# A change to a kernel

A Trainium2 kernel in raw Bass. Each change is traced through the code before it is run; then its result is given, and at the end why.

## The inputs

From the reference program:

~~~python
kernel_name = 'mk_seq_postln_d4_jaxref_r8_877a31'
~~~

The reference program's inputs, by name, type and shape:

~~~text
L0_attn_minibatch: float32 [2, 1024, 128]
L0_attn_Wq: float32 [128, 128]
L0_attn_bq: float32 [128]
L0_attn_Wk: float32 [128, 128]
L0_attn_bk: float32 [128]
L0_attn_Wv: float32 [128, 128]
L0_attn_bv: float32 [128]
L0_ffn_w_q: float32 [128, 2048]
L0_ffn_bn_gamma: float32 [2048]
L0_ffn_bn_beta: float32 [2048]
L0_ffn_keys: float32 [8, 32, 2, 128]
L0_ffn_down_embed: float32 [1024, 128]
L0_ffn_up_embed: float32 [1024, 128]
L1_attn_Wq: float32 [1024, 128]
L1_attn_Wk: float32 [256, 128]
L1_attn_Wv: float32 [256, 128]
L1_attn_Wo: float32 [128, 1024]
L1_ffn_sW1: float32 [1, 128, 512]
L1_ffn_sb1: float32 [1, 512]
L1_ffn_sW2: float32 [1, 512, 128]
L1_ffn_sb2: float32 [1, 128]
L1_ffn_rW1: float32 [15, 128, 256]
L1_ffn_rb1: float32 [15, 256]
L1_ffn_rW2: float32 [15, 256, 128]
L1_ffn_rb2: float32 [15, 128]
L1_ffn_gW: float32 [128, 15]
L1_ffn_gb: float32 [15]
L2_attn_Wq: float32 [128, 128]
L2_attn_Wk: float32 [128, 128]
L2_attn_Wv: float32 [128, 128]
L2_attn_Wo: float32 [128, 128]
L2_attn_Wf: float32 [128, 16]
L2_ffn_Wr: float32 [128, 8]
L2_ffn_Wg: float32 [8, 128, 256]
L2_ffn_Wu: float32 [8, 128, 256]
L2_ffn_Wd: float32 [8, 256, 128]
L2_ffn_Sg: float32 [128, 256]
L2_ffn_Su: float32 [128, 256]
L2_ffn_Sd: float32 [256, 128]
L3_attn_qkv_w: float32 [128, 384]
L3_attn_qkv_b: float32 [384]
L3_attn_proj_w: float32 [128, 128]
L3_attn_proj_b: float32 [128]
L3_ffn_gate_w1: float32 [128, 128]
L3_ffn_gate_b1: float32 [128]
L3_ffn_gate_w2: float32 [8, 128]
L3_ffn_gate_b2: float32 [8]
L3_ffn_W1: float32 [512, 128]
L3_ffn_b1: float32 [512]
L3_ffn_W2: float32 [128, 512]
L3_ffn_b2: float32 [128]
L3_ffn_TW1: float32 [8, 512, 128]
L3_ffn_Tb1: float32 [8, 512]
L3_ffn_TW2: float32 [8, 128, 512]
L3_ffn_Tb2: float32 [8, 128]
~~~

## The kernel

This version passes the check below. Parts that the changes do not touch are left out, as marked.

~~~python
from contextlib import ExitStack
import numpy as np
import concourse.bass as bass
from concourse import mybir
F32 = mybir.dt.float32
BF16 = mybir.dt.bfloat16
U32 = mybir.dt.uint32
ALU = mybir.AluOpType
ACT = mybir.ActivationFunctionType
AX = mybir.AxisListType
P = 128
NT = 16
NG = 4
GT = 4
# ... lines 15 to 18 left out
PH, PKEYS, PTOP = 8, 32, 8
PC = 2 * PH
NKV, HD = 4, 64
FH, FD = 16, 8
# ... lines 23 to 28 left out
    def take(self, *shape):
        n = int(np.prod(shape))
        ap = self.tensor[:, self.at:self.at + n]
        self.at += n
        assert self.at <= self.tensor.shape[1], (self.at, self.tensor.shape)
        if len(shape) == 2:
            ap = ap.rearrange("p (a b) -> p a b", a=shape[0])
        if len(shape) == 3:
            ap = ap.rearrange("p (a b c) -> p a b c", a=shape[0], b=shape[1])
        return ap
class Chain:
    def __init__(self, engine, semaphore):
        self.engine, self.semaphore, self.count = engine, semaphore, 0
    def link(self, ins):
        self.count += 1
        ins.then_inc(self.semaphore, 1)
        self.engine.wait_ge(self.semaphore, self.count)
def bc(ap, axis, n):
    a = ap.unsqueeze(axis)
    shape = list(a.shape)
    shape[axis] = n
    return a.broadcast_to(shape)
def flat(ap):
    return ap.rearrange("p a b -> p (a b)")
class Net:
    def __init__(self, nc, ctx, io):
        self.nc, self.ctx, self.io = nc, ctx, io
        self.signals = {}
        def sb(name, n):
            return ctx.enter_context(nc.sbuf_tensor(name, [P, n], F32))
        self.pairs = [ctx.enter_context(nc.psum_tensor(f"banks{2 * i}{2 * i + 1}", [P, 2 * GW], F32))
                      for i in range(4)]
        self.bank = [self.pairs[i // 2][:, (i % 2) * GW:(i % 2 + 1) * GW] for i in range(8)]
        self.xT = [sb("xT0", TOK), sb("xT1", TOK)]
# ... lines 63 to 68 left out
        self.late = Arena(sb("late_weights", LATE_COLS))
# ... lines 70 to 97 left out
    def norm_act(self, act, n):
        g = n % NG
        act.wait_ge(self["xT_in_psum"], n + 1)
        act.activation(self.xT[(n // NG + 1) % 2][:, g * GW:(g + 1) * GW], self.bank[3], ACT.Copy) \
           .then_inc(self["xT_done"], 1)
# ... lines 103 to 105 left out
    def norm_dve_y(self, dve, n, scalar=0.0, op=ALU.add, twice=False, bank=None):
        g = n % NG
        xT = self.xT[(n // NG) % 2][:, g * GW:(g + 1) * GW]
        out = self.bank[g % 2 if bank is None else bank]
        dve.wait_ge(self["out_ready"], n + 1)
        if twice:
            ins = dve.scalar_tensor_tensor(out=self.yT[:], in0=xT, scalar=2.0, in1=out, op0=ALU.mult, op1=ALU.add)
        else:
            ins = dve.scalar_tensor_tensor(out=self.yT[:], in0=out, scalar=scalar, in1=xT, op0=op, op1=ALU.add)
        ins.then_inc(self["y_ready"], 1)
# ... lines 116 to 118 left out
    def norm_dve_stats(self, dve, ch, n):
        dve.wait_ge(self["y_tokens"], n + 1)
        for k in range(GT):
            ins = dve.bn_stats(self.stats[:, k, :], self.bank[2][:, k * P:(k + 1) * P])
        ch.link(ins)
        for k in range(GT):
            ins = dve.bn_aggr(self.moments[:, k, :], self.stats[:, k, :])
        ch.link(ins)
        dve.tensor_scalar(self.var[:], self.moments[:, :, 1], LN_EPS, None, ALU.add).then_inc(self["variance"], 1)
    def norm_dve_apply(self, dve, n):
        g = n % NG
        dve.wait_ge(self["rstd_done"], n + 1)
        for k in range(GT):
            ins = dve.tensor_scalar(self.x[:, g * GT + k, :], self.bank[2][:, k * P:(k + 1) * P],
                                    self.moments[:, k, 0:1], self.rstd[:, k:k + 1], ALU.subtract, ALU.mult)
        ins.then_inc(self["normed"], 1)
# ... lines 135 to 141 left out
class QueryAttention:
    LAYER = 0
    def __init__(self, net):
        self.net = net
# ... lines 146 to 157 left out
    def pv_wait(self, eng, n):
        if n % 8 == 7:
            eng.wait_ge(self.net["out_ready"], 2 * (n // 8) + 2)
        else:
            eng.wait_ge(self.net["a0_pv_done"], n + 1 - n // 8)
    def pe(self, pe):
        net, bank = self.net, self.net.bank
        xT = net.xT[0]
        pe.wait_ge(net["w0_loaded"], 16 * 10)
        for i in range(2 * NG):
            if i >= 2:
                pe.wait_ge(net["a0_qk_copied"], i - 1)
            pe.matmul(bank[4 + i % 2], self.w[:, i // NG, :], xT[:, (i % NG) * GW:(i % NG + 1) * GW],
                      start=True, stop=True).then_inc(net["a0_qk_psum"], 1)
        for g in range(NG):
            if g >= 2:
                pe.wait_ge(net["a0_v_copied"], g - 1)
            for k in range(GT):
                t = g * GT + k
                mm = pe.matmul(bank[6 + g % 2][:, k * P:(k + 1) * P], xT[:, t * P:(t + 1) * P],
# ... lines 178 to 181 left out
        def scores(n):
# ... lines 183 to 185 left out
            for half in range(j // 4, 2):
                lo = max(P * j, GW * half)
                mm = pe.matmul(net.pairs[2 + n % 2][:, lo:GW * (half + 1)],
# ... lines 189 to 191 left out
        def values(n):
            b, j = divmod(n, 8)
            pe.wait_ge(net["a0_v_scaled"], n + 1)
            for half in range(j // 4, 2):
# ... lines 196 to 200 left out
                if j == 3 + 4 * half:
                    mm.then_inc(net["out_ready"], 1)
# ... lines 203 to 216 left out
    def act(self, act, ch):
        net = self.net
# ... lines 219 to 224 left out
        for n in range(NT):
# ... lines 226 to 229 left out
            act.activation(self.exp[:, n % 2, P * j:1024], net.pairs[2 + n % 2][:, P * j:1024], ACT.Exp,
                           bias=self.negmax[:, n:n + 1], accum_out=self.total[:, n:n + 1]) \
               .then_inc(net["a0_exp_done"], 1)
            if n in (8, 9):
                net.norm_act(act, n - 8)
        net.norm_act(act, 2)
        net.norm_act(act, 3)
    def dve(self, dve, ch):
        net = self.net
        dve.wait_ge(net["w0_loaded"], 16 * 10)
        for g in range(NG):
            dve.wait_ge(net["a0_v_psum"], g + 1)
            dve.tensor_tensor(out=self.v[:, g * GT:(g + 1) * GT, :],
                              in0=net.bank[6 + g % 2].rearrange("p (t d) -> p t d", t=GT),
                              in1=bc(self.bv, 1, GT), op=ALU.add).then_inc(net["a0_v_copied"], 1)
        def maxima(n):
            j = n % 8
            s = net.pairs[2 + n % 2]
# ... lines 248 to 271 left out
        net.norm_dve(dve, ch, 2, twice=True)
        net.norm_dve(dve, ch, 3, twice=True)
# ... lines 274 to 279 left out
class ProductKeys:
# ... lines 281 to 286 left out
        self.net = net
# ... lines 288 to 332 left out
    def pe(self, pe):
        net, bank, x = self.net, self.net.bank, self.net.x
        xT = net.xT[1]
# ... lines 336 to 362 left out
        mm.then_inc(net["p_m"], 1)
# ... lines 364 to 393 left out
        net = self.net
# ... lines 395 to 402 left out
    def sum_pe(self, pe, t, h):
        net, bank = self.net, self.net.bank
# ... lines 405 to 410 left out
        for c in range(8):
            mm = pe.matmul(net.pairs[3][:, c * P:(c + 1) * P], self.wgt[:, h % 2, c * P:(c + 1) * P],
# ... lines 413 to 417 left out
    def down_pe(self, pe, t, half):
        net = self.net
# ... lines 420 to 422 left out
        for c in range(4):
            mm = pe.matmul(net.bank[3][:, c * P:(c + 1) * P], self.down[:, (4 * half + c) * P:(4 * half + c + 1) * P],
                           net.xT[1][:, t * P:(t + 1) * P], start=True, stop=True)
        mm.then_inc(net["p_h"], 1)
    def out_pe(self, pe, g):
        net = self.net
# ... lines 429 to 432 left out
        mm.then_inc(net["out_ready"], 1)
    def sim_pe(self, pe, t):
        net = self.net
# ... lines 436 to 440 left out
    def rank_pe(self, pe, t, h):
        net = self.net
# ... lines 443 to 445 left out
        pair = net.pairs[(2, 0)[h % 2]]
# ... lines 447 to 450 left out
    def act(self, act, ch):
        net = self.net
        net.layer_start(act, 1)
        act.wait_ge(net["p_m"], 1)
# ... lines 455 to 462 left out
        for t in range(NT):
# ... lines 464 to 466 left out
            if k == 1 and g:
                net.norm_act(act, NG + g - 1)
# ... lines 469 to 478 left out
        net.norm_act(act, 2 * NG - 1)
    def turned_act(self, act, t):
        net = self.net
# ... lines 482 to 487 left out
        net = self.net
# ... lines 489 to 493 left out
        net = self.net
# ... lines 495 to 499 left out
    def dve(self, dve, ch):
        net, x = self.net, self.net.x
# ... lines 502 to 504 left out
        ch.link(dve.tensor_tensor(out=self.xc, in0=x, in1=bc(net.bank[4][:, 0:P], 1, NT), op=ALU.subtract))
        ch.link(dve.reduce_sum(self.meancol[:, 0:1], net.xT[1][:], AX.X))
        ch.link(dve.tensor_scalar(self.meancol[:, 1:2], self.meancol[:, 0:1], 1.0 / TOK, None, ALU.mult))
        dve.tensor_scalar(self.xcT, net.xT[1][:], self.meancol[:, 1:2], None, ALU.subtract) \
# ... lines 509 to 521 left out
        dve.tensor_tensor(out=self.ks, in0=self.keysT, in1=bc(self.scale[:, 1, :], 2, PKEYS), op=ALU.mult) \
# ... lines 523 to 530 left out
        for t in range(NT):
            g, k = divmod(t, GT)
            for h in range(PH):
# ... lines 534 to 546 left out
                dve.scalar_tensor_tensor(out=self.wgt[:, h % 2, :], in0=net.pairs[(2, 0)[h % 2]][:, :],
# ... lines 548 to 556 left out
    def gate_dve(self, dve, t):
        net = self.net
# ... lines 559 to 561 left out
        if k == 0 and g:
            dve.wait_ge(net["out_ready"], NG + g)
        dve.tensor_tensor(out=self.gw[:, :, k * P:(k + 1) * P],
                          in0=net.pairs[3][:, :].rearrange("p (c t) -> p c t", c=8),
                          in1=self.gelu, op=ALU.mult).then_inc(net["p_gw"], 1)
    def route(self, dve, ch, t, step):
        net = self.net
# ... lines 569 to 571 left out
        if step == 0:
            dve.wait_ge(net["p_sim_copied"], t + 1)
            for c in range(PC):
                ins = dve.max(self.top[:, c, :], sim[:, c, :])
            ch.link(ins)
# ... lines 577 to 580 left out
        elif step == 1:
            for c in range(PC):
                dve.max_index(self.idx[:, c * PTOP:(c + 1) * PTOP], self.top[:, c, :], sim[:, c, :])
            ch.link(dve.tensor_tensor(out=self.sums, in0=bc(self.top[:, 0:PH, :], 3, PTOP),
                                      in1=bc(self.top[:, PH:PC, :], 2, PTOP), op=ALU.add))
        elif step == 2:
            dve.tensor_copy(self.idxb, self.idx)
            for h in range(PH):
                ins = dve.max(self.best[:, h, :], self.sums[:, h, :, :].rearrange("p i j -> p (i j)"))
            ch.link(ins)
            for h in range(PH):
                ins = dve.match_replace(self.left[:, h, :, :].rearrange("p i j -> p (i j)"), self.best[:, h, :],
                                        self.sums[:, h, :, :].rearrange("p i j -> p (i j)"), NEG)
            ch.link(ins)
        elif step == 3:
# ... lines 596 to 598 left out
            ch.link(dve.tensor_tensor(out=self.prob, in0=bc(self.e8[:, 0:PH, :], 3, PTOP),
                                      in1=bc(self.e8[:, PH:PC, :], 2, PTOP), op=ALU.mult))
            dve.tensor_copy(self.coef[:, 0:PH, :], self.count)
            ch.link(dve.tensor_tensor(out=f(self.prob), in0=f(self.prob), in1=f(self.chosen), op=ALU.mult))
        elif step == 4:
# ... lines 604 to 609 left out
            dve.tensor_tensor(out=self.fx[:, t % 2, :].rearrange("p (h v) -> p h v", h=PH), in0=ed[:, 0:PH, :],
                              in1=bc(self.rz8, 2, PKEYS), op=ALU.mult).then_inc(net["p_factors"], 1)
        elif step == 5:
            idx = self.idxb.rearrange("p (c j) -> p c j", c=PC)
            for s in range(2):
                c = slice(s * PH, (s + 1) * PH)
                ins = dve.tensor_tensor(out=self.onehot[:, c], in0=bc(self.iota, 1, PH),
                                        in1=bc(idx[:, c, :], 2, PKEYS), op=ALU.is_equal)
            ch.link(ins)
        elif step == 6:
            for s in range(2):
                c = slice(s * PH, (s + 1) * PH)
                ins = dve.tensor_tensor(out=self.onehot[:, c], in0=self.onehot[:, c],
                                        in1=bc(self.coef[:, c, :], 2, PKEYS), op=ALU.mult)
            ch.link(ins)
# ... lines 625 to 633 left out
    def pool(self, pool, ch):
        net = self.net
# ... lines 636 to 638 left out
        for t in range(NT):
            pool.wait_ge(net["p_factors"], t + 1)
            for h in range(PH):
# ... lines 642 to 647 left out
                pool.tensor_tensor(out=e, in0=bc(fx[:, h, :], 2, PKEYS), in1=bc(ed[:, PH + h, :], 1, PKEYS),
# ... lines 649 to 651 left out
        net.norm_pool(pool, 2 * NG - 1)
class Lightning:
    LAYER = 2
    ORDER = (8, 9, 0, 1, 2, 3, 4, 5, 6, 7)
    def __init__(self, net):
        self.net = net
        w = net.late
        w.at = 0
        self.wq, self.wqr = w.take(8, P), w.take(8, P)
# ... lines 661 to 671 stand in the diff
        self.turned = a.take(2, GW)
        self.v, self.ktok = a.take(GT, 2 * P), a.take(GT, 2 * P)
        self.qd = a.take(2, 8, P)
        self.vd = a.take(2, 16, HD)
        self.s = a.take(2, GW)
        self.o = a.take(8, GW)
        self.state = a.take(2, 8, P)
    def pe(self, pe):
# ... lines 680 to 696 stand in the diff
                    net.norm_pe_back(pe, n - 1)
# ... lines 698 to 708 stand in the diff
                    o = k * 2 * P + pr * P
                    mm = pe.transpose(net.pairs[2][:, o:o + P], self.k[:, pr, k * P:(k + 1) * P], net.ident)
            mm.then_inc(net["l_kt"], 1)
            pe.wait_ge(net["l_vk_copied"], 2 * (g + 1))
            for k in range(GT):
                t = g * GT + k
                if t % 8 != 7:
                    self.added(pe, t)
                for kv in range(NKV):
                    i = t * NKV + kv
                    pr, half = divmod(kv, 2)
                    rows = slice(half * HD, half * HD + HD)
# ... lines 721 to 724 left out
                    pe.matmul(bank[4 + kv % 2], self.k[rows, pr, k * P:(k + 1) * P],
                              self.q[rows, pr * 4:pr * 4 + 4, k * P:(k + 1) * P], start=True, stop=True) \
                      .then_inc(net["l_scores"], 1)
                    if kv:
                        self.output(pe, t, kv - 1)
                self.output(pe, t, 3)
            pe.wait_ge(net["l_o_copied"], 8 * (g + 1))
            if n >= 2:
                pe.wait_ge(net["y_ready"], n - 1)
            for c in range(8):
                mm = pe.matmul(bank[g % 2], self.wo[:, c, :], self.o[:, c, :], start=(c == 0), stop=(c == 7))
            mm.then_inc(net["out_ready"], 1)
        net.norm_pe_back(pe, 3 * NG - 1)
        net.norm_pe_forth(pe, 3 * NG - 1)
    def added(self, pe, t):
        net = self.net
        pe.wait_ge(net["l_vd"], t + 1)
        if t:
            pe.wait_ge(net["l_state"], t - t // 8)
        pe.wait_ge(net["normed"], 2 * NG + t // GT)
        for kv in range(NKV):
            pr, half = divmod(kv, 2)
            mm = pe.matmul(net.bank[2][half * HD:half * HD + HD, pr * 256:pr * 256 + 256],
                           self.ktok[:, t % GT, kv * HD:(kv + 1) * HD],
                           self.vd[:, t % 2, kv * 4:kv * 4 + 4, :].rearrange("p a b -> p (a b)"),
                           start=True, stop=True)
        mm.then_inc(net["l_added"], 1)
    def output(self, pe, t, kv):
        net = self.net
        k = t % GT
        pr, half = divmod(kv, 2)
        rows = slice(half * HD, half * HD + HD)
        out = net.bank[6 + pr][rows, :]
        first = t % 8 == 0
        if t and half == 0:
            pe.wait_ge(net["l_o_copied"], 2 * (t - 1) + pr + 1)
        if not first:
            pe.wait_ge(net["l_qd"], t + 1)
            pe.wait_ge(net["l_state"], t - t // 8)
            for m in range(4 if half == 0 else 0):
                pe.matmul(net.bank[6 + pr][:, m * P:(m + 1) * P], self.state[:, t % 2, pr * 4 + m, :],
                          self.qd[:, t % 2, pr * 4 + m, :], start=(m == 0), stop=False, skip_group_check=True)
        pe.wait_ge(net["l_decayed"], t * NKV + kv + 1)
        mm = pe.matmul(out, self.v[:, k, kv * HD:(kv + 1) * HD], self.s[:, kv % 2, :], start=first, stop=True,
                       skip_group_check=True)
        mm.then_inc(net["l_out"], 1)
    def act(self, act, ch):
        net = self.net
        net.layer_start(act, 2)
# ... lines 774 to 783 stand in the diff
            for k in range(GT):
                t = g * GT + k
                for pr in range(2):
                    act.wait_ge(net["l_out"], t * NKV + 2 * pr + 2)
                    act.activation(self.o[:, pr * 4:pr * 4 + 4, k * P:(k + 1) * P],
                                   net.bank[6 + pr].rearrange("p (a b) -> p a b", a=4), ACT.Copy) \
                       .then_inc(net["l_o_copied"], 1)
        net.norm_act(act, 3 * NG - 1)
# ... lines 792 to 798 stand in the diff
            if g:
                net.norm_dve_y(dve, 2 * NG + g - 1)
            for p, c in enumerate(self.ORDER):
                if g and p == 1:
                    net.norm_dve_rest(dve, ch, 2 * NG + g - 1)
                i = 10 * g + p
                b = 4 + 2 * (p % 2)
                dve.wait_ge(net["l_qk"], i + 1)
                dst = self.q[:, c, :] if c < 8 else self.k[:, c - 8, :]
                dve.tensor_tensor(out=dst, in0=net.bank[b], in1=self.cos[:, pos:pos + GW], op=ALU.mult)
                if i >= 2:
                    dve.wait_ge(net["l_summed"], i - 1)
                dve.tensor_tensor(out=self.turned[:, p % 2, :], in0=net.bank[b + 1], in1=self.sin[:, pos:pos + GW],
                                  op=ALU.mult).then_inc(net["l_rotated"], 1)
            for k in range(GT):
# ... lines 814 to 816 left out
                for kv in range(NKV):
                    i = t * NKV + kv
                    dve.wait_ge(net["l_scores"], i + 1)
                    if i >= 2:
                        dve.wait_ge(net["l_out"], i - 1)
                    dve.tensor_tensor(out=self.s[:, kv % 2, :], in0=net.bank[4 + kv % 2],
                                      in1=self.decay[:, kv * 4:kv * 4 + 4, :].rearrange("p a b -> p (a b)"),
                                      op=ALU.mult).then_inc(net["l_decayed"], 1)
        net.norm_dve(dve, ch, 3 * NG - 1)
    def update(self, dve, ch, t):
        net = self.net
        old, new = self.state[:, t % 2, :, :], self.state[:, (t + 1) % 2, :, :]
        if t:
            dve.wait_ge(net["l_out"], t * NKV)
        if t % 8:
            dve.wait_ge(net["l_state"], t - t // 8)
            ch.link(dve.tensor_tensor(out=new, in0=old, in1=bc(self.blk, 2, P), op=ALU.mult))
        dve.wait_ge(net["l_added"], t + 1 - t // 8)
        added = net.bank[2].rearrange("p (c e) -> p c e", c=8)
        for half in range(2):
            r = slice(half * HD, half * HD + HD)
            block = new[r, :, half * HD:half * HD + HD]
            if t % 8:
                ins = dve.tensor_tensor(out=block, in0=block, in1=added[r], op=ALU.add)
            else:
                ins = dve.tensor_copy(block, added[r])
# ... lines 843 to 850 stand in the diff
                if g and p == 1:
                    net.norm_pool(pool, 2 * NG + g - 1)
                dst = self.q[:, c, :] if c < 8 else self.k[:, c - 8, :]
# ... lines 854 to 874 stand in the diff
        self.banks = banks
        self.wide = experts + 8 - keep
        a = arena
        self.logit = a.take(NT, 16)
        self.peak, self.total = a.take(NT), a.take(NT)
        self.weights = a.take(NT, 24)
        self.top, self.kept, self.left = a.take(NT, 8), a.take(NT, 8), a.take(NT, 24)
        self.gate = a.take(NT, 16)
        self.parts = a.take(NT * 24).bitcast(BF16).rearrange("p (t s e) -> p t s e", t=NT, s=3)
        self.gateT = turned.take(TOK // 2).bitcast(BF16)
        self.sel = turned.take(experts * P // 2).bitcast(BF16).rearrange("p (e d) -> p e d", e=experts)
    def pe_logits(self, pe, xT, w, b):
        net, E = self.net, self.experts
        for t in range(NT):
            out = net.bank[self.banks[0]][:, t * 16:t * 16 + E]
            mm = pe.matmul(out, xT[:, t * P:(t + 1) * P], w, start=True, stop=(b is None))
# ... lines 891 to 894 left out
        net = self.net
# ... lines 896 to 907 left out
        net, E = self.net, self.experts
# ... lines 909 to 911 left out
        net = self.net
# ... lines 913 to 917 left out
    def pool_sel(self, pool):
        pool.tensor_tensor(out=self.sel[0:48, :, :], in0=bc(self.net.pick[0:48, 0:self.experts], 2, P),
                           in1=bc(self.net.pick[0:48, 0:self.experts], 2, P), op=ALU.mult) \
# ... lines 921 to 928 left out
    def dve(self, dve, ch):
        net, E, keep, wide = self.net, self.experts, self.keep, self.wide
# ... lines 931 to 933 left out
        dve.tensor_tensor(out=self.logit[:, :, 0:E], in0=raw, in1=bc(self.peak, 2, E), op=ALU.subtract) \
# ... lines 935 to 939 left out
        ch.link(dve.tensor_tensor(out=w, in0=w, in1=bc(self.total, 2, E), op=ALU.mult))
        for k in range(NT):
            ins = dve.max(self.top[:, k, :], self.weights[:, k, 0:E])
        ch.link(ins)
        ch.link(dve.tensor_copy(self.kept[:, :, 0:keep], self.top[:, :, 0:keep]))
        for k in range(NT):
            ins = dve.match_replace(self.left[:, k, 0:wide], self.kept[:, k, :], self.weights[:, k, 0:wide], -99.0)
        ch.link(ins)
        ch.link(dve.tensor_tensor(out=self.left[:, :, 0:E], in0=w, in1=self.left[:, :, 0:E], op=ALU.not_equal))
        ch.link(dve.tensor_tensor(out=self.gate[:, :, 0:E], in0=w, in1=self.left[:, :, 0:E], op=ALU.mult))
        if self.renorm is not None:
# ... lines 951 to 953 left out
            ch.link(dve.tensor_tensor(out=self.gate[:, :, 0:E], in0=self.gate[:, :, 0:E],
                                      in1=bc(self.total, 2, E), op=ALU.mult))
# ... lines 956 to 961 left out
class GeluExperts:
# ... lines 963 to 965 left out
        self.net = net
# ... lines 967 to 969 left out
        self.b1 = w.take(C1)
        self.gw = w.take(16)
        self.gb = w.take(16)
        self.b2 = w.take(P)
        a = Arena(net.work)
        self.gates = Gates(net, a, a, 3, E1, 3, None, "g1", (6, 7))
        self.gateT32 = a.take(TOK)
        self.h, self.hg = a.take(3, GW), a.take(3, GW)
    def pe(self, pe):
# ... lines 979 to 985 stand in the diff
            for c in range(C1 + 1):
                i = C1 * g + c
                if c < C1:
                    if i >= 2:
                        pe.wait_ge(net["e1_act"], i - 1)
                    pe.matmul(bank[4 + i % 2], self.w1[:, c, :], xT[:, g * GW:(g + 1) * GW], start=True, stop=True) \
                      .then_inc(net["e1_up"], 1)
                if c:
                    j = i - 1
# ... lines 995 to 1014 left out
                    x = E1 * g + e
                    if x >= 2:
                        pe.wait_ge(net["e1_gated"], 2 * (x - 1))
                    self.gates.pe_spread(pe, bank[6 + x % 2], g, e)
            pe.wait_ge(net["g1_gateT32"], 1)
            pe.matmul(bank[g % 2], self.b2[0:48, :], self.gateT32[0:48, g * GW:(g + 1) * GW], start=False, stop=True) \
              .then_inc(net["out_ready"], 1)
        net.norm_pe_back(pe, 4 * NG - 1)
        net.norm_pe_forth(pe, 4 * NG - 1)
# ... lines 1024 to 1030 stand in the diff
                i = C1 * g + c
                if g == 0 and c == C1S:
                    self.gates.act_turned(act)
                if g and c == self.NORM_FORTH + 1:
                    net.norm_act(act, 3 * NG + g - 1)
                act.wait_ge(net["e1_up"], i + 1)
                if i >= 3:
                    act.wait_ge(net["e1_down"], i - 2)
                act.activation(self.h[:, i % 3, :], net.bank[4 + i % 2], ACT.Gelu, bias=self.b1[:, c:c + 1]) \
                   .then_inc(net["e1_act"], 1)
        net.norm_act(act, 4 * NG - 1)
# ... lines 1042 to 1048 stand in the diff
            for c in range(C1S, C1):
                i = C1 * g + c
                x = E1 * g + (c - C1S) // 2
                dve.wait_ge(net["e1_act"], i + 1)
                dve.wait_ge(net["g1_wide"], x + 1)
                if i >= 3:
                    dve.wait_ge(net["e1_down"], i - 2)
                dve.tensor_tensor(out=self.hg[:, i % 3, :], in0=self.h[:, i % 3, :], in1=net.bank[6 + x % 2],
                                  op=ALU.mult).then_inc(net["e1_gated"], 1)
            net.norm_dve(dve, ch, 3 * NG + g, twice=True)
    def pool(self, pool, ch):
        net = self.net
# ... lines 1061 to 1066 left out
class Forgetting:
# ... lines 1068 to 1077 left out
    def __init__(self, net):
        self.net = net
# ... lines 1080 to 1082 left out
        self.wv, self.wo, self.wf = w.take(P), w.take(P), w.take(16)
# ... lines 1084 to 1123 left out
    def pe(self, pe):
        net, bank = self.net, self.net.bank
        xT = net.xT[0]
        net.layer_start(pe, 4)
        pe.wait_ge(net["w4_loaded"], 16 * 6)
        for g in range(NG):
            pe.matmul(bank[4 + g][0:16, :], self.wf, xT[:, g * GW:(g + 1) * GW], start=True, stop=True) \
              .then_inc(net["f_z"], 1)
        for g in range(NG):
            if g >= 2:
                pe.wait_ge(net["f_v_copied"], g - 1)
            for k in range(GT):
                t = g * GT + k
                mm = pe.matmul(bank[g % 2][:, k * P:(k + 1) * P], xT[:, t * P:(t + 1) * P], self.wv,
                               start=True, stop=True)
            mm.then_inc(net["f_v"], 1)
        for i in range(8):
# ... lines 1141 to 1144 left out
            pe.matmul(bank[4 + i % 4], (self.wq, self.wk)[i // 4], xT[:, (i % 4) * GW:(i % 4 + 1) * GW],
# ... lines 1146 to 1174 left out
        net = self.net
# ... lines 1176 to 1201 left out
        net = self.net
# ... lines 1203 to 1226 left out
        net = self.net
# ... lines 1228 to 1242 left out
        net = self.net
# ... lines 1244 to 1254 left out
    def out_pe(self, pe, b, done):
        net = self.net
# ... lines 1257 to 1259 left out
        for g in (2 * b, 2 * b + 1):
# ... lines 1261 to 1266 left out
            pe.matmul(net.bank[3], self.wo, self.oT, start=True, stop=True).then_inc(net["out_ready"], 1)
# ... lines 1268 to 1275 left out
    def act(self, act, ch):
        net = self.net
# ... lines 1278 to 1296 left out
        for r in range(self.ROUNDS):
            for k in range(self.STEPS):
# ... lines 1299 to 1301 left out
                for pair in range(2):
# ... lines 1303 to 1305 left out
                    act.activation(self.e[:, n % 2, 2 * pair:2 * pair + 2, lo:GW],
                                   net.pairs[2 + pair][:, :].rearrange("p (q t) -> p q t", q=2)[:, :, lo:GW],
# ... lines 1308 to 1311 left out
            if r % 2:
                for g in (r - 1, r):
                    act.wait_ge(net["f_oT"], g + 1)
                    if g:
                        act.wait_ge(net["out_ready"], 4 * NG + g)
                    act.activation(self.oT, net.bank[2], ACT.Copy).then_inc(net["f_oT_copied"], 1)
                    net.norm_act(act, 4 * NG + g)
    def copy_slot(self, act, r, k, step):
        net = self.net
# ... lines 1321 to 1325 left out
    def dve(self, dve, ch):
        net = self.net
# ... lines 1328 to 1350 left out
        for b in range(2):
            c = slice(b * 1024, (b + 1) * 1024)
            ins = dve.tensor_tensor_scan(fl[:, c], z[:, c], za[:, c], 0.0, ALU.mult, ALU.add)
        ins.then_inc(net["f_summed"], 1)
# ... lines 1355 to 1376 left out
        net = self.net
# ... lines 1378 to 1395 left out
        net = self.net
# ... lines 1397 to 1425 left out
    def norm_slot(self, dve, ch, r, step):
        net = self.net
# ... lines 1428 to 1437 left out
        dve.tensor_tensor(out=out, in0=o[:, :, :, 0:FD], in1=bc(rz, 3, FD), op=ALU.mult) \
           .then_inc(net["f_normed"], 1)
    def pool(self, pool, ch):
        net = self.net
# ... lines 1442 to 1454 left out
    def send_splits(self, sp):
        net = self.net
        for n, (i, part) in enumerate(self.CASTS):
            sp.wait_ge(net["f_cast"], n + 1)
            sp.dma_start(self.scratch[i][part], self.parts[i][part][0:(P, P, 16)[i], :]).then_inc(net["f_sent"], 16)
        sp.wait_ge(net["f_sent"], 16 * self.SPLIT_DMAS)
    def stack(self, sp, r):
        net = self.net
        b, hh = divmod(r, 2)
        if r >= 2:
            sp.wait_ge(net["f_pv"], self.STEPS * (r - 1))
        toks, heads = slice(b * 1024, b * 1024 + 1024), slice(8 * hh, 8 * hh + 8)
        for n, (i, j) in enumerate(self.TERMS):
            for dst, src in ((self.qs, self.scratch[0][i]), (self.ks, self.scratch[1][j])):
                sp.dma_start(dst[r % 2][8 * n:8 * n + 8, :, :],
                             src.rearrange("(h d) t -> d h t", d=FD)[:, heads, toks]).then_inc(net[f"f_stacked{r % 2}"], 16)
        if r < 2:
            sp.wait_ge(net["f_filled"], r + 2)
        sp.dma_start(self.ks[r % 2][64:67, :, :], self.scratch[2][:, heads, toks]).then_inc(net[f"f_stacked{r % 2}"], 16)
    def send_maxima(self, sp, n):
        net = self.net
        r, g = divmod(n, 2)
        sp.wait_ge(net["f_unit_read"], self.turn_unit(n) + 1)
        for s in range(3):
            sp.dma_start(self.qs[r % 2][96 + s:97 + s, :, g * GW:(g + 1) * GW],
                         self.mrows[n % 2][8 * s:8 * s + 8, :]).then_inc(net[f"f_mrows{g}"], 16)
class SiluExperts:
# ... lines 1482 to 1486 left out
        self.net = net
# ... lines 1488 to 1497 left out
    def up_pe(self, pe, g, c):
        net, bank = self.net, self.net.bank
        xg = net.xT[1][:, g * GW:(g + 1) * GW]
# ... lines 1501 to 1505 left out
    def pe(self, pe):
        net, bank = self.net, self.net.bank
        net.layer_start(pe, 5)
        pe.wait_ge(net["w5_loaded"], 16 * 4)
        self.gates.pe_logits(pe, net.xT[1], self.wr[:, 0:E2], None)
# ... lines 1511 to 1521 left out
        for g in range(NG):
# ... lines 1523 to 1543 left out
            pe.matmul(bank[g % 2], net.zeros[0:1, 0:P], net.zeros[0:1, :], start=False, stop=True) \
              .then_inc(net["out_ready"], 1)
        net.norm_pe_back(pe, 6 * NG - 1)
        net.norm_pe_forth(pe, 6 * NG - 1)
    def act(self, act, ch):
        net = self.net
# ... lines 1550 to 1556 left out
        for g in range(NG):
            for c in range(C2):
                i = C2 * g + c
                if g and c == self.NORM_FORTH + 1:
                    net.norm_act(act, 5 * NG + g - 1)
# ... lines 1562 to 1565 left out
        net.norm_act(act, 6 * NG - 1)
    def dve(self, dve, ch):
        net = self.net
# ... lines 1569 to 1590 left out
        net = self.net
# ... lines 1592 to 1605 left out
class LinearAttention:
    LAYER = 6
    def __init__(self, net):
        self.net = net
# ... lines 1610 to 1621 left out
        self.kv = a.take(2, P)
        self.oT = a.take(2, GW)
    def pe(self, pe):
        net, bank = self.net, self.net.bank
        xT = net.xT[0]
        net.layer_start(pe, 6)
        pe.wait_ge(net["w6_loaded"], 16 * 5)
        for g in range(NG + 2):
            if g < NG:
                for k in range(GT):
# ... lines 1632 to 1634 left out
                    pe.matmul(bank[4 + k][:, 0:3 * P], xT[:, t * P:(t + 1) * P], self.w, start=True, stop=False)
# ... lines 1636 to 1642 left out
        for g in range(NG):
# ... lines 1644 to 1646 left out
            pe.matmul(bank[g % 2], self.wp, self.oT[:, g % 2, :], start=True, stop=True).then_inc(net["out_ready"], 1)
# ... lines 1648 to 1654 left out
        net, bank = self.net, self.net.bank
# ... lines 1656 to 1668 left out
    def heads_pe(self, pe, g):
        net = self.net
        if g >= 2:
            pe.wait_ge(net["u_oT_copied"], g - 1)
        pe.matmul(net.bank[4 + g % 2], self.kv[:, g // 2, :], self.qT[:, g * GW:(g + 1) * GW],
                  start=True, stop=True).then_inc(net["u_o"], 1)
    def act(self, act, ch):
        net = self.net
# ... lines 1677 to 1698 left out
        for g in range(NG):
            act.wait_ge(net["u_o"], g + 1)
            if g >= 2:
                act.wait_ge(net["out_ready"], 6 * NG + g - 1)
            act.activation(self.oT[:, g % 2, :], net.bank[4 + g % 2], ACT.Copy).then_inc(net["u_oT_copied"], 1)
            if g:
                net.norm_act(act, 6 * NG + g - 1)
        net.norm_act(act, 7 * NG - 1)
# ... lines 1707 to 1710 left out
    def dve(self, dve, ch):
        net = self.net
# ... lines 1713 to 1715 left out
        for g in range(NG):
# ... lines 1717 to 1728 left out
            for k in range(GT):
                qk = self.qkv[:, g * GT + k, 0:2 * P].rearrange("p (h d) -> p h d", d=FD)
                ins = dve.tensor_tensor(out=qk, in0=qk, in1=bc(r[:, k * 32:(k + 1) * 32], 2, FD), op=ALU.mult)
            ins.then_inc(net["u_unit"], 1)
        for b in range(2):
            dve.wait_ge(net["u_kv"], b + 1)
            dve.tensor_tensor(out=self.kv[:, b, :], in0=net.bank[1 - b][:, 0:P], in1=self.blocks,
# ... lines 1736 to 1739 left out
        net = self.net
        for g in range(NG):
            net.norm_pool(pool, 6 * NG + g)
class TaskVectors:
    LAYER = 7
    def __init__(self, net):
        self.net = net
# ... lines 1747 to 1770 left out
    def pe(self, pe):
        net, bank = self.net, self.net.bank
        xT = net.xT[1]
        net.layer_start(pe, 7)
        pe.wait_ge(net["w7_loaded"], 16 * 12)
        for g in range(NG):
            pe.matmul(bank[4 + g], self.gw1, xT[:, g * GW:(g + 1) * GW], start=True, stop=True) \
# ... lines 1778 to 1784 left out
        for g in range(NG):
# ... lines 1786 to 1788 left out
            for c in range(C3 + 1):
                i = C3 * g + c
                if c < C3:
                    if i >= 2:
                        pe.wait_ge(net["t_act"], i - 1)
                    pe.matmul(bank[4 + i % 2], self.m1[:, b, c * P:(c + 1) * P], xT[:, g * GW:(g + 1) * GW],
# ... lines 1795 to 1807 left out
            pe.matmul(bank[g % 2], net.zeros[0:1, 0:P], net.zeros[0:1, :], start=False, stop=True) \
              .then_inc(net["out_ready"], 1)
        net.norm_pe_back(pe, 8 * NG - 1)
    def act(self, act, ch):
        net = self.net
# ... lines 1813 to 1830 left out
    def dve(self, dve, ch):
        net = self.net
# ... lines 1833 to 1841 left out
        for b in range(2):
# ... lines 1843 to 1847 left out
            ch.link(dve.tensor_tensor(out=self.tmp, in0=self.tb1, in1=bc(g, 1, C3), op=ALU.mult))
# ... lines 1849 to 1854 left out
            for m, tw, w in ((m1, self.tw1, self.w1), (m2, self.tw2, self.w2)):
                for e in range(E3):
                    ins = dve.scalar_tensor_tensor(out=m, in0=tw[:, e, :], scalar=g[:, e:e + 1],
                                                   in1=(m if e else w), op0=ALU.mult, op1=ALU.add)
                    if e + 1 < E3:
                        ch.link(ins)
                ins.then_inc(net["t_merged"], 1)
# ... lines 1862 to 1872 left out
def build(nc, io, out):
    with ExitStack() as ctx:
        net = Net(nc, ctx, io)
        layers = [make(net) for make in LAYERS]
        query, keys, light, gelu, forget, silu, linear, tasks = layers
        block = ctx.enter_context(nc.Block())
        def load(eng, name, dst, src):
            eng.dma_start(dst, io[src]).then_inc(net[name], 16)
        @block.sync
        def _(sp):
            loads0 = [(net.xT[0][:], "xT"), (query.w, "a0_w"), (query.b, "a0_b"), (query.bv, "a0_bv"),
                      (query.mask, "a0_mask"), (net.ident, "ident"), (net.ones, "ones"),
                      (net.minus_half, "minus_half"), (net.half, "half"), (net.pick[0:48, :], "pick")]
            loads1 = [(keys.wq, "p_wq"), (keys.wqT, "p_wqT"), (keys.keysT, "p_keysT"), (keys.down, "p_down"),
                      (keys.up, "p_up"), (keys.gamma, "p_gamma"), (keys.beta, "p_beta"), (keys.iota32, "p_iota"),
                      (keys.coef_y, "p_coef"), (keys.invn, "p_invn"),
                      (keys.spread32, "p_spread")]
            loads4 = [(forget.wq, "f_wq"), (forget.wk, "f_wk"), (forget.wv, "f_wv"), (forget.wo, "f_wo"),
                      (forget.wf, "f_wf"), (forget.mask_n32, "f_mask_n")]
            loads6 = [(linear.w, "u_w"), (linear.b[0:1, :], "u_b"), (linear.wp, "u_wp"), (linear.bp, "u_bp"),
# ... lines 1893 to 1900 stand in the diff
            loads7 = [(tasks.tw1, "t_tw1"), (tasks.w1, "t_w1"), (tasks.w2, "t_w2"), (tasks.gw1, "t_gw1"),
                      (tasks.gw2, "t_gw2"), (tasks.gb1, "t_gb1"), (tasks.gb2, "t_gb2"), (tasks.b1, "t_b1"),
                      (tasks.tb1, "t_tb1"), (tasks.b2, "t_b2"), (tasks.tb2, "t_tb2")]
# ... lines 1904 to 1912 stand in the diff
            for dst, src in loads7:
                load(sp, "w7_loaded", dst, src)
            forget.send_splits(sp)
            forget.stack(sp, 0)
            forget.stack(sp, 1)
            for dst, src in loads5:
                load(sp, "w5_loaded", dst, src)
            for n in range(2 * forget.ROUNDS):
                forget.send_maxima(sp, n)
                if n in (2, 4):
                    forget.stack(sp, n // 2 + 1)
            sp.wait_ge(net["out_ready"], 6 * NG)
            load(sp, "w7_loaded", tasks.tw2, "t_tw2")
            for g in range(NG):
                sp.wait_ge(net["normed"], 7 * NG + g + 1)
                sp.dma_start(out[:, g * GT:(g + 1) * GT, :], net.x[:, g * GT:(g + 1) * GT, :]) \
                  .then_inc(net["stored"], 16)
            sp.wait_ge(net["stored"], 16 * NG)
# ... lines 1931 to 1949 left out
def constants():
# ... lines 1951 to 1955 left out
    inv = 1.0 / 10000.0 ** (np.arange(0, HD, 2, dtype=np.float64) / HD)
    angle = np.concatenate([np.outer(np.arange(1024, dtype=np.float64), inv)] * 2, axis=-1).T
    sign = np.where(np.arange(HD) < HD // 2, -1.0, 1.0)[:, None]
    diff = t[None, :] - t[:, None]
    decay = np.where(diff[:, None, :] >= 0, np.exp(-slopes[None, :, None] * np.maximum(diff, 0)[:, None, :]), f(0))
    head = np.array([[4 * (2 * (c // 4) + half) + c % 4 for c in range(8)] for half in range(2)])
    rows = np.repeat(head, HD, axis=0)
# ... lines 1963 to 1967 left out
    return {
# ... lines 1969 to 1975 left out
        "l_cos": np.tile(np.cos(angle), (2, 1)).astype(f), "l_sin": np.tile(np.sin(angle) * sign, (2, 1)).astype(f),
        "l_decay": decay.astype(f),
        "l_qdec": np.exp(-slopes[rows][:, :, None] * (t + 1)[None, None, :]).astype(f),
        "l_kdec": np.exp(-slopes[None, :] * (P - 1 - t)[:, None]).astype(f),
        "l_blk": np.exp(-slopes[rows] * f(P)).astype(f),
# ... lines 1981 to 1983 left out
def kernel(**inputs):
# ... lines 1985 to 1992 left out
    arr["xT"] = w[a0 + "minibatch"].reshape(TOK, P).T
# ... lines 1994 to 2005 left out
    lq = w[l1 + "Wq"].reshape(2, 2, 4, HD, P)
    lk = w[l1 + "Wk"].reshape(2, 2, HD, P)
# ... lines 2008 to 2014 left out
    arr["l_wo"] = w[l1 + "Wo"].reshape(P, 2, 2, 4, HD).transpose(2, 4, 1, 3, 0).reshape(P, 8, P)
# ... lines 2016 to 2054 left out
~~~

## The check

Each version is built for the chip and then run in the instruction-level simulator with its race detector on. The run must end, and the outputs must be finite and agree with the reference within bounds. A version can fail by a data race, a semaphore race, a deadlock, NaN or inf, wrong values, a read of memory that it has not written, or a refusal by the build. The simulator fills memory that was never written with NaN and refuses most reads of bytes that still belong to an earlier tile. The race detector takes semaphore waits and drains, with what follows from them, as order. Queue order serves between TensorE's matmuls and transposes, except in the row-tile case below; on another engine it does not order a compute instruction's write after an earlier compute instruction's read, whatever the distance. It also counts as data races, when nothing orders them, two engines on one PSUM bank and 32-partition quadrant, reads included; two matmuls from different row tiles of one tiling mode into one bank and quadrant; and two Pool instructions in which different Q7 cores both read or both write the same 16 partitions, the cores being counted from each operand's start partition. A wait on an engine's compute instruction covers its earlier compute instructions. Most reads of SBUF or PSUM bytes last written under another tensor's name are refused, padding included.

## Change 1, to the kernel above

~~~diff
--- before.py
+++ after.py
@@ -661,11 +661,11 @@
         self.wk, self.wkr = w.take(2, P), w.take(2, P)
         self.wv = w.take(2 * P)
         self.wo = w.take(8, P)
-        self.cos, self.sin = w.take(1024), w.take(1024)
+        self.kdec = w.take(16)
+        self.blk = w.take(8)
         self.decay = w.take(16, P)
         self.qdec = w.take(8, P)
-        self.kdec = w.take(16)
-        self.blk = w.take(8)
+        self.cos, self.sin = w.take(1024), w.take(1024)
         a = Arena(net.work)
         self.q = a.take(8, GW)
         self.k = a.take(2, GW)
@@ -680,17 +680,22 @@
         net, bank = self.net, self.net.bank
         xT = net.xT[0]
         net.layer_start(pe, 2)
-        pe.wait_ge(net["w2_loaded"], 16 * 12)
+        pe.wait_ge(net["w2_loaded"], 16 * 10)
         for g in range(NG):
             n = 2 * NG + g
             xg = xT[:, g * GW:(g + 1) * GW]
+            for k in range(GT):
+                t = g * GT + k
+                mm = pe.matmul(net.pairs[3][:, k * 2 * P:(k + 1) * 2 * P], xT[:, t * P:(t + 1) * P], self.wv,
+                               start=True, stop=True)
+            mm.then_inc(net["l_v"], 1)
             for p, c in enumerate(self.ORDER):
                 i = 10 * g + p
                 w, wr = (self.wq[:, c, :], self.wqr[:, c, :]) if c < 8 else (self.wk[:, c - 8, :], self.wkr[:, c - 8, :])
                 if i >= 2:
                     pe.wait_ge(net["l_rotated"], i - 1)
-                if p == 1 and g:
-                    pe.wait_ge(net["l_o_copied"], 8 * g)
+                if p == 1:
+                    pe.wait_ge(net["l_vk_copied"], 2 * g + 1)
                 pe.matmul(bank[4 + 2 * (p % 2)], w, xg, start=True, stop=True)
                 pe.matmul(bank[5 + 2 * (p % 2)], wr, xg, start=True, stop=True).then_inc(net["l_qk"], 1)
                 if g and p == 0:
@@ -698,11 +703,6 @@
                 if g and p == 4:
                     net.norm_pe_forth(pe, n - 1)
             pe.wait_ge(net["l_rotated"], 10 * (g + 1))
-            for k in range(GT):
-                t = g * GT + k
-                mm = pe.matmul(net.pairs[3][:, k * 2 * P:(k + 1) * 2 * P], xT[:, t * P:(t + 1) * P], self.wv,
-                               start=True, stop=True)
-            mm.then_inc(net["l_v"], 1)
             pe.wait_ge(net["l_summed"], 10 * g + 2)
             for k in range(GT):
                 for pr in range(2):
@@ -774,10 +774,12 @@
         for g in range(NG):
             if g:
                 act.wait_ge(net["out_ready"], 2 * NG + g)
-                net.norm_act(act, 2 * NG + g - 1)
+                act.wait_ge(net["l_vd"], GT * g)
             act.wait_ge(net["l_v"], g + 1)
             act.activation(self.v.rearrange("p a b -> p (a b)"), net.pairs[3][:, :], ACT.Copy) \
                .then_inc(net["l_vk_copied"], 1)
+            if g:
+                net.norm_act(act, 2 * NG + g - 1)
             act.wait_ge(net["l_kt"], g + 1)
             act.activation(self.ktok.rearrange("p a b -> p (a b)"), net.pairs[2][:, :], ACT.Copy) \
                .then_inc(net["l_vk_copied"], 1)
@@ -792,7 +794,8 @@
     def dve(self, dve, ch):
         net = self.net
         net.layer_start(dve, 2)
-        dve.wait_ge(net["w2_loaded"], 16 * 12)
+        dve.wait_ge(net["w2_loaded"], 16 * 10)
+        dve.wait_ge(net["w3_loaded"], 16 * 2)
         dve.wait_ge(net["l_cleared"], 1)
         for g in range(NG):
             pos = (g % 2) * GW
@@ -843,8 +846,9 @@
         ins.then_inc(net["l_state"], 1)
     def pool(self, pool, ch):
         net = self.net
-        pool.wait_ge(net["w2_loaded"], 16 * 12)
+        pool.wait_ge(net["w2_loaded"], 16 * 10)
         net.layer_start(pool, 2)
+        pool.wait_ge(net["w3_loaded"], 16 * 2)
         pool.memset(self.state, 0.0).then_inc(net["l_cleared"], 1)
         for g in range(NG):
             for p, c in enumerate(self.ORDER):
@@ -854,21 +858,30 @@
                 pool.wait_ge(net["l_rotated"], 10 * g + p + 1)
                 pool.tensor_tensor(out=dst, in0=dst, in1=self.turned[:, p % 2, :], op=ALU.add) \
                     .then_inc(net["l_summed"], 1)
+                if p == 4:
+                    self.decayed_values(pool, g * GT)
             pool.wait_ge(net["l_summed"], 10 * (g + 1))
-            pool.wait_ge(net["l_vk_copied"], 2 * g + 1)
             for k in range(GT):
                 t = g * GT + k
                 if t >= 2:
                     pool.wait_ge(net["l_out"], (t - 1) * NKV)
-                    pool.wait_ge(net["l_added"], t - 1 - (t - 1) // 8)
+                    pool.wait_ge(net["l_qd"], t - 1)
                 pool.tensor_tensor(out=self.qd[:, t % 2, :, :], in0=self.q[:, :, k * P:(k + 1) * P], in1=self.qdec,
                                    op=ALU.mult).then_inc(net["l_qd"], 1)
-                for kv in range(NKV):
-                    ins = pool.tensor_tensor(out=self.vd[:, t % 2, kv * 4:kv * 4 + 4, :],
-                                             in0=bc(self.v[:, k, kv * HD:(kv + 1) * HD], 1, 4),
-                                             in1=bc(self.kdec[:, kv * 4:kv * 4 + 4], 2, HD), op=ALU.mult)
-                ins.then_inc(net["l_vd"], 1)
+                if k:
+                    self.decayed_values(pool, t)
         net.norm_pool(pool, 3 * NG - 1)
+    def decayed_values(self, pool, t):
+        net = self.net
+        pool.wait_ge(net["l_vk_copied"], 2 * (t // GT) + 1)
+        if t >= 2:
+            pool.wait_ge(net["l_vd"], t - 1)
+            pool.wait_ge(net["l_added"], t - 1 - (t - 1) // 8)
+        for kv in range(NKV):
+            ins = pool.tensor_tensor(out=self.vd[:, t % 2, kv * 4:kv * 4 + 4, :],
+                                     in0=bc(self.v[:, t % GT, kv * HD:(kv + 1) * HD], 1, 4),
+                                     in1=bc(self.kdec[:, kv * 4:kv * 4 + 4], 2, HD), op=ALU.mult)
+        ins.then_inc(net["l_vd"], 1)
 class Gates:
     def __init__(self, net, arena, turned, layer, experts, keep, renorm, tag, banks):
         self.net, self.layer, self.experts, self.keep, self.renorm, self.tag = net, layer, experts, keep, renorm, tag
@@ -979,7 +992,7 @@
         net, bank = self.net, self.net.bank
         xT = net.xT[1]
         net.layer_start(pe, 3)
-        pe.wait_ge(net["w3_loaded"], 16 * 6)
+        pe.wait_ge(net["w3_loaded"], 16 * 8)
         self.gates.pe_logits(pe, xT, self.gw[:, 0:E1], self.gb[0:1, 0:E1])
         for g in range(NG):
             n = 3 * NG + g
@@ -1024,7 +1037,7 @@
     def act(self, act, ch):
         net = self.net
         net.layer_start(act, 3)
-        act.wait_ge(net["w3_loaded"], 16 * 6)
+        act.wait_ge(net["w3_loaded"], 16 * 8)
         self.gates.act_exp(act)
         for g in range(NG):
             for c in range(C1):
@@ -1042,7 +1055,7 @@
     def dve(self, dve, ch):
         net = self.net
         net.layer_start(dve, 3)
-        dve.wait_ge(net["w3_loaded"], 16 * 6)
+        dve.wait_ge(net["w3_loaded"], 16 * 8)
         self.gates.dve_fill(dve)
         self.gates.dve(dve, ch)
         for g in range(NG):
@@ -1893,8 +1906,7 @@
                       (linear.blocks, "u_blocks")]
             loads2 = [(light.wq, "l_wq"), (light.wqr, "l_wqr"), (light.wk, "l_wk"), (light.wkr, "l_wkr"),
                       (light.wv, "l_wv"), (light.wo, "l_wo"), (light.cos, "l_cos"), (light.sin, "l_sin"),
-                      (light.decay, "l_decay"), (light.qdec, "l_qdec"), (light.kdec, "l_kdec"),
-                      (light.blk, "l_blk")]
+                      (light.kdec, "l_kdec"), (light.blk, "l_blk")]
             loads3 = [(gelu.w1, "e1_w1"), (gelu.w2, "e1_w2"), (gelu.b1, "e1_b1"),
                       (gelu.gw[:, 0:E1], "e1_gw"), (gelu.gb[0:1, 0:E1], "e1_gb"), (gelu.b2[0:48, :], "e1_b2")]
             loads5 = [(silu.wg, "e2_wg"), (silu.wu, "e2_wu"), (silu.wd, "e2_wd"), (silu.wr[:, 0:E2], "e2_wr")]
@@ -1904,9 +1916,13 @@
             for n, loads in ((0, loads0), (1, loads1), (4, loads4), (6, loads6)):
                 for dst, src in loads:
                     load(sp, f"w{n}_loaded", dst, src)
-            sp.wait_ge(net["out_ready"], 2 * NG)
+            sp.wait_ge(net["p_m"], 1)
             for dst, src in loads2:
                 load(sp, "w2_loaded", dst, src)
+            sp.wait_ge(net["out_ready"], 2 * NG)
+            load(sp, "w3_loaded", light.decay, "l_decay")
+            load(sp, "w3_loaded", light.qdec, "l_qdec")
+            sp.wait_ge(net["w3_loaded"], 16 * 2)
             for dst, src in loads3:
                 load(sp, "w3_loaded", dst, src)
             sp.wait_ge(net["out_ready"], 3 * NG)
~~~

### Trace

1. The diff, hunk by hunk.
- `Lightning.__init__`: `kdec`, `blk`, `decay`, `qdec`, `cos`, `sin` change offsets in `net.late`.
- `pe`: the `w2_loaded` wait becomes 160. The `v` matmuls into `pairs[3]` (banks 6, 7) move ahead of the projections. The p == 1 wait becomes `l_vk_copied` 2g+1 in place of `l_o_copied` 8g.
- `act`: a new wait on `l_vd` 4g. The v copy moves ahead of `norm_act`.
- `dve`: waits become `w2_loaded` 160 and `w3_loaded` 32.
- `pool`: the same two waits. `vd` work moves to `decayed_values`, called at p == 4 for t = 4g and after `qd` for k = 1..3. A `l_qd` wait is added.
- `GeluExperts`: three waits go from 96 to 128.
- `sync`: `loads2` loses `decay` and `qdec` and starts after `p_m` 1. Those two go on `w3_loaded` after `out_ready` 8, followed by a wait of 32.

2. Layout. wq 1024 + wqr 1024 + wk 256 + wkr 256 + wv 256 + wo 1024 = 3840. Then kdec ends at 3856, blk at 3864, decay at 5912, qdec at 6936, cos and sin at 8984. The old order also ended at 3840 + 2048 + 2048 + 1024 + 24 = 8984. The arena need is unchanged and no slices overlap.

3. DMA counts. `loads2` now holds wq, wqr, wk, wkr, wv, wo, cos, sin, kdec, blk: 10 entries, 160. `w3_loaded` gets 2 + 6 = 8 entries, 128. Can the wait for 32 be met by a mixture of DMAs? The Trainium skill's DMA page says that two DMAs in flight on one semaphore can fill a count early. `sp.wait_ge(net["w3_loaded"], 16 * 2)` stands before `loads3` is issued, so only the two wanted DMAs can make 32. Both 160 and 128 are full totals. This closes for the printed waits. Whether `GeluExperts.pool` waits on `w3_loaded` is left out.

4. Who needs the late pair? `decay` is read by DVE and `qdec` by Pool, and each waits for 32. PE reads wq, wqr, wk, wkr, wv, wo, all under 160. `cos`, `sin`, `blk` on DVE and `kdec` on Pool are also under 160.

5. Does the early load overwrite bytes that layer 1 still reads? Columns 0..3864 and 6936..8984 are written once `p_m` is 1. `p_m` is raised by the PE instruction `mm.then_inc(net["p_m"], 1)`, which covers earlier PE reads and what those waited for. Act's first printed work in layer 1 follows `act.wait_ge(net["p_m"], 1)`. The range 3864..6936 stays untouched until `out_ready` 8, when layer 1's output is complete. Where `ProductKeys` places its buffers (lines 288 to 332) is left out, so the printed lines show no conflict and cannot exclude one.

6. v matmul on banks 6, 7. At g = 0 the old p = 1 projection wrote these banks after the same `layer_start`. The new writer comes one projection sooner, with no cross-engine wait skipped at g = 0, since p < 2 had none. At g = 1 the last readers are Act's `o` copies; before the `wo` matmul PE ran `pe.wait_ge(net["l_o_copied"], 8 * (g + 1))` = 8. That makes the removed 8g wait redundant. DVE's last reads of banks 6, 7 were under `l_rotated` 10g. At g = 3 the o-copy count is 24, likewise waited.

7. Projection p = 1 into banks 6, 7 against Act's v copy. `l_vk_copied` runs v, k, v, k: 1, 2, 3, 4, so 2g+1 = 1, 3, 5, 7 are exactly the v copies. p = 0 uses banks 4, 5, whose last readers are the `s` multiplications, waited through `l_decayed`. DVE reads 6, 7 only after `l_qk` 10g+2, later than the copy. No bank is shared in time.

8. Later in the group: PE still waits `l_rotated` 10(g+1) before the transposes into `pairs[2]`, and that also frees banks 6, 7 for `output`. `l_vk_copied` 2(g+1) still follows the transposes, so v and ktok are ready.

9. Overwriting `self.v`. Readers in group g-1 are PE `output` and Pool `decayed_values`. PE's are covered by `out_ready` 8+g. Pool's reach t = 4g-1, so `l_vd` = 4g. Could t = 7, which PE's `added` skips, escape? For g = 2 Act waits for 8, which includes t = 7. Closed by `act.wait_ge(net["l_vd"], GT * g)`.

10. First v write, g = 0. It is now ordered after `l_v` 1 alone rather than after ten rotations. The work columns 6144..7168 belonged to layer 1. PE and Act both pass `layer_start(…, 2)`, whose body is left out. The printed data chain has layer 1's last `out_ready` behind the `p_gw` products, and the normalised input behind DVE `normed` and Pool's rstd. An `xT` wait in `layer_start` would carry all of that, but it cannot be read here.

11. `vd` slots. t = 0, 1 need no wait. t = 4 waits `l_vd` 3 and `l_added` 3 (t = 0, 1, 2), so slot 0's reader t = 2 is done. t = 8 waits `l_added` 7-0 = 7 (t = 0..6), reader t = 6 done. t = 9 waits 8-1 = 7, reader t = 5 done; slot 1 was rewritten by t = 7 without a PE read, and `l_vd` 8 covers that write. t = 15 waits 14-1 = 13: t = 0..6 and 8..13, reader t = 13 done.

12. `qd` slots. t = 4 waits `l_out` 12, so t = 2's reads are finished, and `l_qd` 3, so qd(2) is complete. t = 15 waits 56 and 14. DVE's next write of `self.q` follows `l_qk`, behind PE's `l_qd` wait in `output` for t = 3, 7, 11, none of them a first token tile. Pool operands all start at partition 0, so the same cores serve the same partitions.

13. Deadlock, g = 1. PE: v matmuls, p = 0, norm back, then waits for v copy 3. Act needs `out_ready` 9 (PE, group 0), `l_vd` 4 (Pool, t = 3) and `l_v` 2. Pool's t = 3 needs `l_out` 8, `l_qd` 2, `l_added` 2, `l_vk_copied` 1, `l_vd` 2: all group 0. Act then copies and enters `norm_act`, fed by PE at p = 4, which of Act's work in this group needed only the copy. The order v copy before `norm_act` is essential, and it holds. Pool at p = 4 stops for `l_vk_copied` 3 and `l_added` 3, already reachable; DVE's `l_summed` waits resume after it. DVE at p = 1 needs y_tokens and Pool's norm, reached after p = 0. At g = 0 Pool's p = 4 call needs only copy 1.

14. Deadlock in SP. `p_m` needs layers 0 and 1, whose loads are already issued. `out_ready` 8 needs no layer 2 weights. The `w3_loaded` wait needs only SP's own DMAs. Layer 2 starts after both. No cycle.

15. Weighing. Banks, slots, counts and the cyclic waits all close. The riskiest new access is the early DMA into `net.late`; its ordering line is `sp.wait_ge(net["p_m"], 1)`, sound only if the unprinted layer 1 buffers in those columns die by then. The split that keeps 3864..6936 back until `out_ready` 8 is consistent with that. Second is an unseen `w3_loaded` wait on Pool. No fault follows from the printed lines, so the forecast is a pass, with a data race as the main alternative.

Verdict before the run: it passes the check (chance of passing: 80 in 100).

### Result

The version failed with a data race.

~~~text
RaceCondition: Single-core race (core 0)
WRITE(late_weights) without proper synchronization with prior op READ(late_weights) which is Pool instruction #265, but this WRITE is only synchronized with Pool instructions through #264. The current op is SDMA packets on HWDGE queue of SP (qSPDynamicHW) engines 0,1,2,3,4,5,6,7,8,9,10,11,12,13,14,15 (#50 on engine 0).
Prior Instruction I-15840 :  PL TensorTensor wait:S[l_added]>=13 out=[dt.float32@work_set+11264:[[22850, 128], [1, 256]]] in=[dt.float32@work_set+6912:[[22850, 128], [0, 4], [1, 64]], dt.float32@late_weights_set+3840:[[9120, 128], [1, 4], [0, 64]]] op=AluOpType.mult 
Current Instruction I-106 :  SP DMACopy wait:S[out_ready]>=12 out=[dt.float32@late_weights_set:[[9120, 128], [1, 4096]]] in=[dt.float32@in_t_tw1_set:[[4096, 128], [1, 4096]]] queue=qSPDynamicHW mode=Copy oob_is_err=True cce_op=AluOpType.bypass single_packet=False ant_dge_precooked=True  update:S[w7_loaded]+=16
~~~

## Trying a fix

The message sets a Pool read of `late_weights` at +3840 against the SP load of `t_tw1` into columns 0 to 4095. That read is `self.kdec` for kv = 0; the output, `work_set`+11264, is slot 1 of `vd`, and `l_added` >= 13 makes it t = 15. The SP waits only for `out_ready` 12. PE's `output` waits for `l_qd` 16, which stops at the preceding Pool instruction, #264, the `qd` product. `added` skips t = 15, so no PE wait reaches `l_vd` 16. The set-off is `self.kdec = w.take(16)` moved from column 8960 to 3840, under `tw1`. The SP must also wait for the last `l_vd`. That wait keeps the new layout. `blk`, `qdec`, `decay`, `cos` and `sin` are covered through `l_state`, `l_qd`, `l_decayed` and `l_rotated`.

~~~diff
--- before.py
+++ after.py
@@ -1927,4 +1927,5 @@
                 load(sp, "w3_loaded", dst, src)
             sp.wait_ge(net["out_ready"], 3 * NG)
+            sp.wait_ge(net["l_vd"], NT)
             for dst, src in loads7:
                 load(sp, "w7_loaded", dst, src)
~~~

`decayed_values` runs once for each of 16 tiles and raises `l_vd` on its last product, so a count of 16 covers all four reads of `kdec` at t = 15. Pool needs nothing that the SP loads after this point, so no cycle arises. No space or DMA count changes. The remaining risk is a later fault that the stop hid; layers 1 and 2 had largely run by then, which makes a pass likely. Chance of passing: 90 in 100.

The patched version passed the check.

The pass confirms that `sp.wait_ge(net["l_vd"], NT)` orders the last `kdec` read before `loads7`. The patched version was not run on a chip. It cures the fault with only the missing order. All of change 1 stays; `loads7` loses its possible overlap with Pool's final `vd` product. The other place to mend is `if k:`, which could skip t = 15; skipping t = 7 as well would need the later `l_vd` counts lowered, or Act's wait for 8 would never be met. That `l_state` covers `blk` rests on left-out `update` calls.

## Why change 1 failed

A DMA write needs an order after the last read of the same columns, even a read whose result nobody uses. The old kernel left the t = 15 product just as unwaited; its `kdec` address, beyond column 4095, kept it off `tw1`.

The order is missing on a chip too, but the value is dead: only `added` reads `vd`, never for t = 15. By the code, this pair would spoil no result; not run.

The trace in hindsight. Step 5 asked only which layer 1 readers the incoming load could hit. No step asked who overwrites the new offsets when layer 2 ends, although step 2 had computed the end of `kdec` at 3856. Step 4 closed `kdec` with the load's arrival alone.

Step 9 had the other half: it named t = 7 as a tile that `added` skips, and found Act's `l_vd` 8 for it. It did not ask the same of t = 15, where Act's last `l_vd` wait is 12 and PE's is 15.

Step 14 treated SP only for deadlock and did not follow `sp.wait_ge(net["out_ready"], 3 * NG)` into `loads7`. The printed lines showed the new offset and the uncovered final product. That a load from column 0 reaches 3840 could be suspected from the `loads7` names; the place and width of `tw1` are first given by the message.

Step 15's forecast of a pass was wrong, and its race candidate was the layer 1 side. The patched version adds the SP wait that such a check would have asked for.

To carry over. When a change moves buffers inside a shared arena, check each new offset against the next load that reuses it as well as the previous owner. Follow that load's wait back to the last reader on each engine, including reads whose result nobody consumes.
